# A change to a kernel

A Trainium2 kernel in raw Bass for eight cores. Each change is traced through the code before it is run; then its result is given, and at the end why.

## The inputs

From the reference program:

~~~python
kernel_name = 'mk_seq_preln_d1_jaxref_2048_8db6a9'
def setup_inputs(seed: int = 0):
    np.random.seed(seed)
    _w = jnp.asarray
    def _L0_attn_setup():
        import jax, jax.numpy as jnp
        import numpy as np
        HIDDEN = 2048
        NUM_HEADS = 16
        NUM_KV_HEADS = 16
        QK_NOPE = 128
        QK_ROPE = 64
        HEAD_DIM = QK_NOPE + QK_ROPE
        V_HEAD = 128
        KV_LORA = 512
        Q_LORA = 1536
        EPS = 1e-06
        def rmsnorm(x, w):
            var = jnp.mean(x * x, axis=-1, keepdims=True)
            return x * jax.lax.rsqrt(var + EPS) * w
        key = jax.random.key(seed)
        ks = jax.random.split(key, 8)
        s = lambda fan_in: 1.0 / np.sqrt(fan_in)
        return {'hidden_states': jax.random.normal(ks[0], (2, 2048, HIDDEN), jnp.float32), 'q_a_w': jax.random.normal(ks[1], (HIDDEN, Q_LORA), jnp.float32) * s(HIDDEN), 'q_a_ln_w': jnp.ones((Q_LORA,), jnp.float32), 'q_b_w': jax.random.normal(ks[2], (Q_LORA, NUM_HEADS * HEAD_DIM), jnp.float32) * s(Q_LORA), 'kv_a_w': jax.random.normal(ks[3], (HIDDEN, KV_LORA + NUM_KV_HEADS * QK_ROPE), jnp.float32) * s(HIDDEN), 'kv_a_ln_w': jnp.ones((KV_LORA,), jnp.float32), 'kv_b_w': jax.random.normal(ks[4], (KV_LORA, NUM_KV_HEADS * (QK_NOPE + V_HEAD)), jnp.float32) * s(KV_LORA), 'o_w': jax.random.normal(ks[5], (NUM_HEADS * V_HEAD, HIDDEN), jnp.float32) * s(NUM_HEADS * V_HEAD)}
    _L0_attn_in = _L0_attn_setup()
    def _L0_ffn_setup():
        import jax, jax.numpy as jnp
        import numpy as np
        TOPK = 2
        key = jax.random.key(seed)
        ks = jax.random.split(key, 6)
        B, T, H, S, r, ad = (2, 4096, 2048, 32, 16, 32)
        h = jax.random.normal(ks[0], (B, T, H), dtype=jnp.float32)
        Wr = jax.random.normal(ks[1], (S, H), dtype=jnp.float32) * 0.02
        U = jax.random.normal(ks[2], (S, H, r), dtype=jnp.float32) * 0.02
        V = jax.random.normal(ks[3], (S, r, H), dtype=jnp.float32) * 0.02
        attr = jax.random.normal(ks[4], (S, ad), dtype=jnp.float32) * 0.02
        Wa = jax.random.normal(ks[5], (1, ad), dtype=jnp.float32) * 0.02
        return {'h': h, 'Wr': Wr, 'U': U, 'V': V, 'attr': attr, 'Wa': Wa}
    _L0_ffn_in = _L0_ffn_setup()
    _d = {
        "L0_attn_hidden_states": _L0_attn_in["hidden_states"],
        "L0_attn_q_a_w": _L0_attn_in["q_a_w"],
        "L0_attn_q_a_ln_w": _L0_attn_in["q_a_ln_w"],
        "L0_attn_q_b_w": _L0_attn_in["q_b_w"],
        "L0_attn_kv_a_w": _L0_attn_in["kv_a_w"],
        "L0_attn_kv_a_ln_w": _L0_attn_in["kv_a_ln_w"],
        "L0_attn_kv_b_w": _L0_attn_in["kv_b_w"],
        "L0_attn_o_w": _L0_attn_in["o_w"],
        "L0_ffn_Wr": _L0_ffn_in["Wr"],
        "L0_ffn_U": _L0_ffn_in["U"],
        "L0_ffn_V": _L0_ffn_in["V"],
        "L0_ffn_attr": _L0_ffn_in["attr"],
        "L0_ffn_Wa": _L0_ffn_in["Wa"],
    }
    _x0 = _d["L0_attn_hidden_states"]
    _d["L0_attn_hidden_states"] = jax.random.normal(jax.random.fold_in(jax.random.key(seed), 1), (8, 2048, 2048), dtype=_x0.dtype)
    del _x0
    return _d
~~~

## The kernel

This version passes the check below. Parts that the changes do not touch are left out, as marked.

~~~python
import math
import contextlib
import numpy as np
import ml_dtypes
import concourse.bass as bass
import concourse.mybir as mybir
from concourse.bass_utils import run_bass_kernel_spmd
F32 = mybir.dt.float32
BF16 = mybir.dt.bfloat16
AX = mybir.AxisListType.X
ALU = mybir.AluOpType
ACT = mybir.ActivationFunctionType
T = 2048
D = 2048
NH = 16
DN = 128
DR = 64
DV = 128
QL = 1536
KL = 512
NE = 32
RK = 16
NTC = T // 128
SCALE = float(np.float32(1.0) / np.sqrt(np.float32(DN + DR)))
O_ID = 0
# ... lines 26 to 52 stand in the diff
P_VA = 50176
P_WR = 88576
P_AT = 25600
P_H2 = 66560
P_H2T = 68608
P_Z = 72704
P_ZT = 73728
# ... lines 60 to 70 stand in the diff
F_MX = 4560
F_T4 = 4562
# ... lines 73 to 76 left out
F_NB = 4575
F_RZ = 4577
NF = 4592
NX = 5
NA = 4
# ... lines 82 to 91 stand in the diff
        "at_st1", "at_st2", "o_pe", "x2_ev", "at_in0",
        "at_in1", "at_in2", "at_in3", "xr_in0", "xr_in1", "xr_in2", "xr_in3",
        "xr_in4", "out_st0", "out_st1", "out_st2", "out_st3", "out_st4",
# ... lines 95 to 102 stand in the diff
        return big.rearrange("p (f t) -> p f t", t=stride)[:, :, 0:w]
    pad = stride - w
    big = arena[:, base - pad: base - pad + n * stride]
    return big.rearrange("p (f t) -> p f t", t=stride)[:, :, pad:stride]
# ... lines 107 to 110 left out
def proj_groups(h):
    pair = (h + 1) // 2
    qr = [("qr", pair, t) for t in ((0, 1) if h % 2 else (2, 3))] if pair < NH // 2 else []
    if h == 0:
        qr = [("qr", 0, t) for t in range(4)]
    kn = [("kn", h, t) for t in range(4)]
    qn = [("qn", h, t) for t in range(4)]
    v = [("v", h, t) for t in range(4)]
    nk, nq = [("nk", h, 0)], [("nq", h, 0)]
    order = kn + qn[:1] + nk + qn[1:] + qr + v[:1] + nq + v[1:]
# ... lines 121 to 128 left out
def fill_table(h):
# ... lines 130 to 138 left out
    done = spent = 0
    at = 0
    for n in range(LAST_FILL + 1):
        spent += own[n]
        goal = total * (n + 1) / (LAST_FILL + 1)
        while todo and (spent + done < goal or n == LAST_FILL):
            num, kind, whose, part, size, ns = todo[0]
# ... lines 146 to 155 left out
NQ_STEP = [next(n for n in range(NS) for p in FILL[h][n] if p[1] == "nq" and p[5] == p[6])
           if h + 1 < NH else None for h in range(NH)]
def ow_at(k):
    return A_OW + 2048 * k if k < 12 else 33792 + 2048 * (k - 12)
# ... lines 160 to 167 stand in the diff
    ow = nc.dram_tensor("ow", [NH * DV, D], F32, kind="ExternalInput").ap()
    wrt = nc.dram_tensor("wrt", [128, 16 * NE], F32, kind="ExternalInput").ap()
    ua = nc.dram_tensor("ua", [128, 16 * NE * RK], F32, kind="ExternalInput").ap()
    va = nc.dram_tensor("va", [128, 4 * D], F32, kind="ExternalInput").ap()
# ... lines 172 to 176 left out
    kr_spill = nc.dram_tensor("kr_spill", [NH * DR, T], BF16, kind="Internal").ap()
    attn_spill = nc.dram_tensor("attn_spill", [T, NH * DV], BF16, kind="Internal").ap()
# ... lines 179 to 182 left out
    with contextlib.ExitStack() as es:
        AB = es.enter_context(nc.sbuf_tensor("AB", [128, NB], BF16))
        AF = es.enter_context(nc.sbuf_tensor("AF", [128, NF], F32))
        PS = es.enter_context(nc.psum_tensor("PS", [128, 4096], F32))
        S = {n: es.enter_context(nc.semaphore(n)) for n in SEMS}
        def B(off, w, p0=0, p1=128):
            return AB[p0:p1, off:off + w]
        def F(off, w, p0=0, p1=128):
            return AF[p0:p1, off:off + w]
        def PB(b, o=0, w=512, p0=0, p1=128):
# ... lines 193 to 198 stand in the diff
            return XRING[c % NX][:, 512 * g:512 * g + 512]
        def PBH(b, o=0, w=1024):
            return PS[:, 512 * b:512 * b + 512].bitcast(BF16)[:, o:o + w]
        def ST(i):
            return AF[:, F_ST + i: F_ST + i + 1]
# ... lines 204 to 207 left out
        def sync_program(e):
            e.dma_start(B(O_ID, 128), ident_h).then_inc(S["const"], 16)
            e.dma_start(B(O_KEEP, 128), keep_h).then_inc(S["const"], 16)
# ... lines 211 to 229 stand in the diff
                    sync_load_kr(e, h + 1)
                for qg in range(4):
                    n = 4 * h + qg
                    e.wait_ge(S["at_ev"], n + 1)
                    dst = attn_spill[512 * qg:512 * qg + 512, 128 * h:128 * (h + 1)].rearrange(
# ... lines 235 to 237 left out
            for b in range(NAT):
                e.wait_ge(S[f"at_st{b}"], 16 * len(range(b, 4 * NH, NAT)))
# ... lines 240 to 254 left out
                        sync_load_x(e, c + NX)
            for b in range(NX):
# ... lines 257 to 262 stand in the diff
            dst = B(P_AT + 2048 * (c % NA), 2048).rearrange("p (f t) -> p f t", t=128)
            e.dma_start_transpose(dst, attn_spill[128 * c:128 * (c + 1), :]).then_inc(
                S[f"at_in{c % NA}"], 16)
        def sync_load_x(e, c):
            e.dma_start(XRING[c % NX], x[128 * c:128 * (c + 1), :]).then_inc(
                S[f"xr_in{c % NX}"], 16)
# ... lines 269 to 283 stand in the diff
                    S["wow"], 16)
            for h in range(NH):
                if h + 2 < NH:
                    e.wait_ge(S["pj_pe"], G_BASE[h + 1])
                    pool_load_head(e, h + 2)
                if h == NH - 1:
                    e.wait_ge(S["pj_pe"], G_BASE[NH])
                    for k in range(12, 16):
                        e.dma_start(B(ow_at(k), 2048), ow[128 * k:128 * (k + 1), :]).then_inc(
                            S["wow"], 16)
                    e.dma_start(B(P_WR, 512), wrt).then_inc(S["wffn"], 16)
                    for k in range(2):
                        e.dma_start(B(P_UA + 4096 * k, 4096),
                                    ua[:, 4096 * k:4096 * (k + 1)]).then_inc(S["wffn"], 16)
                    for k in range(2):
                        e.dma_start(B(P_VA + 4096 * k, 4096),
                                    va[:, 4096 * k:4096 * (k + 1)]).then_inc(S["wffn"], 16)
                for n, (qg, j, r) in enumerate(STEPS):
                    if j >= 4 * qg:
                        st = NS * h + n
                        e.wait_ge(S["exp_act"], st + 1)
# ... lines 305 to 368 stand in the diff
            for h in range(NH):
                for n in range(NS):
                    st = NS * h + n
                    if st + 1 < NS * NH:
# ... lines 373 to 378 left out
            e.wait_ge(S["wow"], 256)
            e.wait_ge(S["at_ev"], 4 * NH)
            for i in range(NTC + 3):
                pe_out_step(e, i)
        def pe_out_step(e, i):
            if i < NTC:
                e.wait_ge(S[f"at_in{i % NA}"], 16 * (i // NA + 1))
            if i == 1:
                e.wait_ge(S["wffn"], 16 * 5)
# ... lines 388 to 440 left out
        def pe_proj(e, num, kind, whose, part, first, end, size):
            bank = 6 + num % 2
            b = whose % 2
            if first == 0:
                if num >= 2:
                    e.wait_ge(S["pj_ev"], num - 1)
                if kind in ("kn", "v"):
                    e.wait_ge(S[f"wkv{b}"], 16 * (whose // 2 + 1))
                elif kind == "qn":
                    e.wait_ge(S[f"wq{b}"], 16 * (whose // 2 + 1))
                elif kind == "qr":
                    e.wait_ge(S[f"wr{b}"], 16 * (whose // 2 + 1))
                else:
# ... lines 454 to 470 stand in the diff
                else:
                    rope, t = divmod(k, 4)
                    ones = O_ONE + 32 * (1 + b) if rope and kind == "nq" else O_ONE
                    m = e.matmul(PB(bank, 0, 512, 32 * t, 32 * t + 32), B(ones, 32),
# ... lines 475 to 478 left out
        def pe_scores(e, st):
# ... lines 480 to 482 left out
            if n == 0:
                e.wait_ge(S["pj_ev"], place(h, "nq") + 1)
# ... lines 485 to 490 left out
            e.matmul(PB(st % 2, o, w), B(A_KR + 2048 * b + 128 * j, 128),
                     B(A_QR + 2048 * ((h // 2) % 2) + q0, w), start=False, stop=True,
                     skip_group_check=True).then_inc(S["s_pe"], 1)
        def pe_pv(e, st):
# ... lines 495 to 498 left out
            if n == 0:
                e.wait_ge(S["pj_ev"], G_BASE[h + 1])
# ... lines 501 to 504 left out
            order = [*range(r + 1, 4), r] if masked else range(4)
            opened = set()
            for i in order:
                if masked and i == r:
                    e.wait_ge(S["mask_rdy"], 16 * h + j + 1)
                m = e.matmul(PB(2 + 2 * (gen % 2) + i // 2, 129 * (i % 2), 129),
                             B(p + 128 * i, 128), B(A_V + 2112 * (h % 2) + 132 * j, 129),
                             start=(j == 0 and i // 2 not in opened), stop=False,
# ... lines 513 to 589 stand in the diff
            for h in range(NH):
                for n in range(NS):
                    st = NS * h + n
                    for num, kind, whose, part, _, end, size in FILL[h][n]:
                        if end == size:
                            dve_proj(e, num, kind, whose, part)
# ... lines 596 to 598 left out
                        dve_gen(e, st - 1)
# ... lines 600 to 605 stand in the diff
                    if g == 0:
                        e.wait_ge(S[f"xr_in{i % NX}"], 16 * (i // NX + 1))
                    e.wait_ge(S["o_pe"], 4 * i + g + 1)
                    e.tensor_add(XR(i, g), PB((4 * i + g) % 3), XR(i, g)).then_inc(S["x2_ev"], 1)
                if i >= 3:
                    c = i - 3
                    e.wait_ge(S["out_pe"], 4 * c + g + 1)
                    e.scalar_tensor_tensor(XR(c, g), PB(3), ST(S_F0 + c % 3), XR(c, g),
                                           ALU.mult, ALU.add).then_inc(S["out_ev"], 1)
                if i < NTC:
                    e.drain()
                    e.bn_stats(F(F_BN + 6 * g, 6), XR(i, g))
            if i < NTC:
                e.drain()
                e.bn_aggr(F(F_ST + S_MEAN, 2), F(F_BN, 24))
                e.drain()
                e.tensor_scalar(ST(S_VARR), ST(S_VAR), 1e-5, None, ALU.add).then_inc(
# ... lines 623 to 628 left out
            if 1 <= i <= NTC:
# ... lines 630 to 646 left out
                e.scalar_tensor_tensor(ga, em, 1.0, F(F_AWB, 32), ALU.mult, ALU.mult,
                                       accum_out=ST(S_GA))
                if c >= 2:
                    e.wait_ge(S["zt_pe"], c - 1)
                e.drain()
# ... lines 652 to 654 left out
                e.tensor_tensor(z, hu, em.unsqueeze(2).to_broadcast([128, NE, RK]),
                                ALU.mult).then_inc(S["z_rdy"], 1)
        def dve_proj(e, num, kind, whose, part):
            bank = 6 + num % 2
            b = whose % 2
            e.wait_ge(S["pj_pe"], num + 1)
            if kind in ("nk", "nq"):
                e.tensor_reduce(F(F_MX + (kind == "nk"), 1), PB(bank), AX, ALU.max).then_inc(
# ... lines 663 to 666 left out
            if kind == "v":
# ... lines 668 to 674 stand in the diff
                    if h >= 1:
                        e.wait_ge(S["pj_pe"], place(h - 1, "nq") + 1)
                    dve_squares(e, A_KN + 2048 * (h % 2), A_KR + 2048 * (h % 2))
# ... lines 678 to 680 left out
        def dve_squares(e, nope, rope):
            e.drain()
            e.tensor_tensor(B(A_SQ, 2048), B(nope, 2048), B(nope, 2048), ALU.mult)
            e.tensor_tensor(B(A_SQ + 2048, 2048), B(rope, 2048), B(rope, 2048),
                            ALU.mult).then_inc(S["sq_rdy"], 1)
        def dve_bound(e):
            e.drain()
            for q in range(4):
                e.tensor_copy(F(F_T4 + 2 * q, 2, 0, 32), F(F_MX, 2, 32 * q, 32 * q + 32))
            e.drain()
            e.tensor_reduce(F(F_M2, 2, 0, 32),
                            F(F_T4, 8, 0, 32).rearrange("p (g c) -> p c g", c=2), AX, ALU.max)
            e.drain()
            e.tensor_tensor(F(F_PR, 1, 0, 32), F(F_M2, 1, 0, 32), F(F_M2 + 1, 1, 0, 32),
                            ALU.mult).then_inc(S["bp_rdy"], 1)
# ... lines 696 to 701 left out
        def dve_gen(e, st):
# ... lines 703 to 712 left out
            e.drain()
            e.tensor_tensor(
                B(A_AT + 512 * (gen % NAT), 512).rearrange("p (b i v) -> p b i v", b=2, v=128),
# ... lines 716 to 746 stand in the diff
                for n, (qg, j, r) in enumerate(STEPS):
# ... lines 748 to 752 left out
                    e.activation(B(A_P + 512 * (st % NP) + o, w), PB(st % 2, o, w), ACT.Exp,
                                 bias=F(F_NB + h % 2, 1), scale=SCALE).then_inc(S["exp_act"], 1)
# ... lines 755 to 758 left out
        def act_bound(e, h):
            e.wait_ge(S["bp_rdy"], h + 1)
            e.activation(F(F_LR, 1, 0, 32), F(F_PR, 1, 0, 32), ACT.Ln, bias=0.0,
                         scale=1.0).then_inc(S["bl_act"], 1)
            e.wait_ge(S["bl_act"], h + 1)
            e.activation(F(F_RT2, 1, 0, 32), F(F_LR, 1, 0, 32), ACT.Exp, bias=0.0,
                         scale=0.5).then_inc(S["bs_act"], 1)
        def act_out_step(e, i):
# ... lines 767 to 788 left out
            if 1 <= i <= NTC:
                e.wait_ge(S["m8_rdy"], i)
                e.activation(F(F_ESB, 32), PB(7, 0, NE), ACT.Exp, bias=ST(S_NEGM1), scale=1.0,
                             accum_out=ST(S_ZR)).then_inc(S["re_act"], 1)
# ... lines 793 to 809 left out
def rows_in(w):
    k = w.shape[0] // 128
# ... lines 812 to 819 stand in the diff
        2, 1, 0, 3)).reshape(NH // 2, 128, QL)
    kvb = np.asarray(inputs["L0_attn_kv_b_w"], dtype=f32).reshape(4, 128, NH, 2, 128)
    kvb = np.ascontiguousarray(kvb.transpose(2, 1, 3, 0, 4)).reshape(NH, 128, 1024)
    ow = np.ascontiguousarray(inputs["L0_attn_o_w"], dtype=f32)
    wrt = rows_in(np.asarray(inputs["L0_ffn_Wr"], dtype=f32).T)
    ua = rows_in(np.asarray(inputs["L0_ffn_U"], dtype=f32).transpose(1, 0, 2).reshape(D, NE * RK))
    va = rows_in(np.asarray(inputs["L0_ffn_V"], dtype=f32).reshape(NE * RK, D))
    attrt = np.ascontiguousarray(np.asarray(inputs["L0_ffn_attr"], dtype=f32).T)
# ... lines 828 to 834 stand in the diff
    x = np.ascontiguousarray(np.asarray(inputs["L0_attn_hidden_states"], dtype=np.float32))
# ... lines 836 to 843 left out
~~~

## The check

Each version is built for the chip and then run in the instruction-level simulator with its race detector on. The run must end, and the outputs must be finite and agree with the reference within bounds. A version can fail by a data race, a semaphore race, a deadlock, NaN or inf, wrong values, a read of memory that it has not written, or a refusal by the build. The simulator fills memory that was never written with NaN and refuses most reads of bytes that still belong to an earlier tile.

## Change 1, to the kernel above

~~~diff
--- before.py
+++ after.py
@@ -26,27 +26,31 @@
 O_ATTRB = 656
 O_WAB = 128
 O_ONE = 576
+O_ONEF = 256
 O_KEEP = 864
 O_LN1 = 1024
 O_QLAT = 33792
-O_WBIG = 58368
-O_LN1T = 82944
-O_QLT = 84992
-O_TRB = 86528
 O_KVLAT = 88576
 NB = 96768
 A_OW = 1024
-A_WQ = 25600
-A_WR = 28672
-A_WKV = 31744
+A_W0 = 66560
+A_W1 = 25600
+A_SQ = 29696
 A_QN = 58368
 A_QR = 62464
-A_KN = 66560
-A_V = 70656
-A_KR = 74880
-A_SQ = 78976
+A_KN = 70656
+A_V = 74752
+A_KR = 78976
 A_P = 83072
 A_AT = 86144
+L_W = 58368
+L_X = 64512
+L_H = 72704
+L_KR = 72704
+L_SQ = 76800
+L_QACC = 80896
+L_KVACC = 84992
+L_LOG = 87040
 NP = 6
 NAT = 3
 P_UA = 41984
@@ -60,11 +64,13 @@
 F_QLN = 128
 F_KVLN = 140
 F_ST = 144
+F_EPS = F_ST + 47
 F_ESB = F_ST + 48
 F_MASKF = F_ST + 80
 F_SC2 = F_ST + 112
 F_XB = 304
 F_X2S = 2352
+F_RQ = 2352
 F_BN = 4400
 F_RT = 4432
 F_AWB = 4528
@@ -82,10 +88,11 @@
 (S_SSUM, S_M, S_S2, S_VARR, S_RSTD, S_MX, S_NEGMS, S_Z, S_LNZ, S_B2,
  S_MEAN, S_VAR, S_NEGM1, S_ZR, S_S2G, S_DEN, S_REC, S_GA, S_F0, S_F1, S_F2,
  S_SB, S_SC, S_T0, S_T1) = range(25)
-SEMS = ("const", "small", "wqa", "wkva", "wow", "wffn",
-        "aw_act", "x_in", "ln_var", "ln_log", "ln_rstd", "ln_out",
-        "rms_var", "rms_log", "rms_rstd", "rms_out", "tr_pe", "tr_ev",
-        "qraw_pe", "qraw_ev", "kv_pe", "kv_ev", "kr_st", "consts",
+SEMS = ("const", "small", "wow", "wffn",
+        "aw_act", "x_in0", "x_in1", "x_in2", "x_in3", "ln_var", "ln_log", "ln_rstd", "ln_out",
+        "one_rdy", "ax_pe", "ax_ev", "u_pe", "u_ev", "usq", "uacc", "slog", "srstd",
+        "wa0", "wa1", "wa2", "wa3", "wa4", "wa5", "wb0", "wb1", "wb2",
+        "kr_st0", "kr_st1", "kr_st2", "kr_st3",
         "wq0", "wq1", "wr0", "wr1", "wkv0", "wkv1", "kr_in0", "kr_in1",
         "set_rdy", "pj_pe", "pj_ev", "sq_rdy", "bp_rdy", "bl_act", "bs_act",
         "bias_rdy", "s_pe", "exp_act", "mask_rdy", "pv_pe", "at_ev", "at_st0",
@@ -95,8 +102,43 @@
         "l2_var", "l2_log", "l2_rstd", "h2_rdy", "t2_pe", "t2_ev", "hu_pe",
         "m8_rdy", "re_act", "z_rdy", "zt_pe", "zt_ev", "out_pe", "out_ev",
         "awb_pe")
-TR_B = 7 * NTC
-TR_E = TR_B + 3 * NTC
+NE1 = 6
+NKV = 4
+NQ0 = 4
+NKR = 16
+NBLK = 24
+NU = 6
+NSQ = 4
+def unit_order():
+    first = [(0, n) for n in range(4)] + [(1, n) for n in range(4)]
+    first += [(0, 4), (0, 5), (1, 4), (1, 5)]
+    first += [(g, n) for g in (2, 3) for n in range(NE1)]
+    return first + [(g, n) for n in range(NE1, NBLK) for g in range(4)]
+UNITS = unit_order()
+UNIT = {u: i for i, u in enumerate(UNITS)}
+def aux_order():
+    def t(*cs):
+        return [("t", c, half) for c in cs for half in range(2)]
+    order = t(0, 1, 2, 3, 4) + [("kv", 0, 0)] + t(5, 6, 7) + [("kv", 1, 0)]
+    order += t(8, 9, 10, 11) + [("kv", 2, 0)] + t(12, 13, 14, 15) + [("kv", 3, 0)]
+    return order + [("q", g, 0) for g in range(4)]
+AUX = {a: i for i, a in enumerate(aux_order())}
+SUMS = {a: i for i, a in enumerate(a for a in aux_order() if a[0] != "t")}
+SQUARED = [u for u in UNITS if u[1] < NKR]
+SQ_AT = {u: i for i, u in enumerate(SQUARED)}
+ADDED = {u: i for i, u in enumerate(u for u in SQUARED if u[1] not in (0, NQ0))}
+def weight_at(n):
+    return O_QLAT + 2048 * (6 + n) if n < NE1 else L_W + 2048 * ((n - NE1) % 3)
+def weight_sem(n):
+    return f"wa{n}" if n < NE1 else f"wb{(n - NE1) % 3}"
+def weight_count(n):
+    return 16 if n < NE1 else 16 * ((n - NE1) // 3 + 1)
+def a_wkv(b):
+    return A_W1 if b else A_W0
+def a_wq(b):
+    return a_wkv(b) + 1024
+def a_wr(b):
+    return a_wkv(b) + 2560
 def strided_cols(arena, base, n, stride, w, limit=NB):
     if base + n * stride <= limit:
         big = arena[:, base: base + n * stride]
@@ -160,8 +202,7 @@
 def build():
     nc = bass.Bass("TRN2", target_bir_lowering=False)
     x = nc.dram_tensor("x", [T, D], F32, kind="ExternalInput").ap()
-    qa = nc.dram_tensor("qa", [D, QL], F32, kind="ExternalInput").ap()
-    kva = nc.dram_tensor("kva", [D, QL], F32, kind="ExternalInput").ap()
+    wab = nc.dram_tensor("wab", [NBLK, 128, 2048], F32, kind="ExternalInput").ap()
     qbn = nc.dram_tensor("qbn", [NH, 128, QL], F32, kind="ExternalInput").ap()
     qbr = nc.dram_tensor("qbr", [NH // 2, 128, QL], F32, kind="ExternalInput").ap()
     kvb = nc.dram_tensor("kvb", [NH, 128, 1024], F32, kind="ExternalInput").ap()
@@ -193,6 +234,7 @@
             return PS[p0:p1, 512 * b + o: 512 * b + o + w]
         def BF(off, w):
             return AB[:, off:off + 2 * w].bitcast(F32)
+        XIN = (F(F_XB, 2048), F(F_X2S, 2048), BF(L_X, 2048), BF(L_X + 4096, 2048))
         XRING = (F(F_XB, 2048), F(F_X2S, 2048), BF(89088, 2048), BF(A_QN, 2048),
                  BF(A_QR, 2048))
         def XR(c, g):
@@ -211,19 +253,19 @@
             e.dma_start(F(F_QLN, 12), qln).then_inc(S["const"], 16)
             e.dma_start(F(F_KVLN, 4), kvln).then_inc(S["const"], 16)
             for c in range(NTC):
-                if c >= 1:
-                    e.wait_ge(S["ln_out"], c)
-                e.dma_start(F(F_XB, 2048), x[128 * c:128 * (c + 1), :]).then_inc(S["x_in"], 16)
-            for c in range(NTC):
-                e.wait_ge(S["tr_ev"], TR_B + 3 * c + 2)
-                src = B(O_LN1T, 1024).rearrange("p (f t) -> p f t", t=128)
-                dst = kr_spill[0:1024, 128 * c:128 * (c + 1)].rearrange(
-                    "(f p) t -> p f t", p=128)
-                e.dma_start(dst, src).then_inc(S["kr_st"], 16)
-            e.wait_ge(S["kr_st"], 16 * NTC)
-            e.wait_ge(S["set_rdy"], 1)
-            sync_load_kr(e, 0)
-            sync_load_kr(e, 1)
+                if c >= 4:
+                    e.wait_ge(S["ln_out"], c - 3)
+                e.dma_start(XIN[c % 4], x[128 * c:128 * (c + 1), :]).then_inc(
+                    S[f"x_in{c % 4}"], 16)
+            for p in range(NH // 2):
+                for g in range(4):
+                    e.wait_ge(S["u_ev"], UNIT[g, NKR + p] + 1)
+                    e.dma_start(kr_spill[128 * p:128 * (p + 1), 512 * g:512 * (g + 1)],
+                                B(L_KR + 512 * g, 512)).then_inc(S[f"kr_st{g}"], 16)
+                if p == 1:
+                    e.wait_ge(S["set_rdy"], 1)
+                    sync_load_kr(e, 0)
+                    sync_load_kr(e, 1)
             for h in range(NH):
                 if 1 <= h < NH - 1:
                     e.wait_ge(S["s_pe"], NS * h)
@@ -257,6 +299,9 @@
                 e.wait_ge(S[f"out_st{b}"], 16 * len(range(b, NTC, NX)))
         def sync_load_kr(e, h):
             b = h % 2
+            if b == 0:
+                for g in range(4):
+                    e.wait_ge(S[f"kr_st{g}"], 16 * (h // 2 + 1))
             e.dma_start(B(A_KR + 2048 * b, 2048, 64 * b, 64 * b + 64),
                         kr_spill[64 * h:64 * h + 64, :]).then_inc(S[f"kr_in{b}"], 16)
         def sync_load_at(e, c):
@@ -269,15 +314,29 @@
         def gpsimd_program(e):
             e.dma_start(B(O_ATTRB, NE, 0, NE), attrt).then_inc(S["small"], 16)
             e.dma_start(B(O_WAB, 128, 0, NE), wac).then_inc(S["small"], 16)
-            for k in range(16):
-                e.dma_start(B(O_WBIG + 1536 * k, 1536),
-                            qa[128 * k:128 * (k + 1), :]).then_inc(S["wqa"], 16)
-            e.wait_ge(S["qraw_pe"], NTC)
-            for k in range(16):
-                e.dma_start(B(O_WBIG + 1536 * k, 1536),
-                            kva[128 * k:128 * (k + 1), :]).then_inc(S["wkva"], 16)
-            e.wait_ge(S["kv_pe"], NTC)
+            for n in range(4):
+                pool_load_block(e, n)
+            for n in range(4, NE1):
+                if n == 4:
+                    e.wait_ge(S["x_in3"], 16)
+                pool_load_block(e, n)
+            e.memset(BF(O_ONEF, 128), 1.0).then_inc(S["one_rdy"], 1)
+            for n in range(1, 4):
+                pool_add(e, 0, n)
+            e.wait_ge(S["x_in3"], 32)
+            for n in range(NE1, NE1 + 3):
+                pool_load_block(e, n)
+            for g, n in UNITS[4:4 * NE1]:
+                if n not in (0, NQ0):
+                    pool_add(e, g, n)
+            for n in range(NE1, NKR):
+                for g in range(4):
+                    pool_add(e, g, n)
+                pool_load_block(e, n + 3)
+            for n in range(NKR, NBLK - 3):
+                pool_load_block(e, n + 3)
             pool_load_head(e, 0)
+            e.wait_ge(S["u_pe"], len(UNITS))
             pool_load_head(e, 1)
             for k in range(12):
                 e.dma_start(B(ow_at(k), 2048), ow[128 * k:128 * (k + 1), :]).then_inc(
@@ -305,64 +364,91 @@
                         dg = B(A_P + 512 * (st % NP) + 128 * r, 128)
                         e.tensor_tensor(dg, dg, B(O_KEEP, 128), ALU.mult).then_inc(
                             S["mask_rdy"], 1)
+        def pool_load_block(e, n):
+            if n >= NE1 + 3:
+                e.wait_ge(S["u_pe"], UNIT[3, n - 3] + 1)
+            e.dma_start(B(weight_at(n), 2048), wab[n]).then_inc(S[weight_sem(n)], 16)
+        def pool_add(e, g, n):
+            u = g, n
+            e.wait_ge(S["usq"], SQ_AT[u] + 1)
+            acc = BF(L_KVACC + 1024 * (g % 2) if n < NQ0 else L_QACC + 1024 * g, 512)
+            e.tensor_tensor(acc, acc, BF(L_SQ + 1024 * (ADDED[u] % NSQ), 512), ALU.add).then_inc(
+                S["uacc"], 1)
         def pool_load_head(e, h):
             b = h % 2
-            e.dma_start(B(A_WKV + 1024 * b, 1024), kvb[h]).then_inc(S[f"wkv{b}"], 16)
-            e.dma_start(B(A_WQ + 1536 * b, 1536), qbn[h]).then_inc(S[f"wq{b}"], 16)
+            e.dma_start(B(a_wkv(b), 1024), kvb[h]).then_inc(S[f"wkv{b}"], 16)
+            e.dma_start(B(a_wq(b), 1536), qbn[h]).then_inc(S[f"wq{b}"], 16)
             for p in ((0,) if h == 0 else ((h + 1) // 2,) if h % 2 and h + 1 < NH else ()):
-                e.dma_start(B(A_WR + 1536 * (p % 2), 1536), qbr[p]).then_inc(
+                e.dma_start(B(a_wr(p % 2), 1536), qbr[p]).then_inc(
                     S[f"wr{p % 2}"], 16)
-        def pe_transposes(e, src_off, cnt, bank):
-            for i in range(cnt):
-                m = e.matmul(PB(bank, 128 * i, 128), B(src_off + 128 * i, 128), B(O_ID, 128),
-                             start=True, stop=True, skip_group_check=True)
-            m.then_inc(S["tr_pe"], 1)
-        def pe_lora(e, c, done):
+        def pe_ln_transposes(e, c):
+            e.wait_ge(S["ln_out"], c + 1)
+            for half in range(2):
+                a = AUX["t", c, half]
+                if a >= 2:
+                    e.wait_ge(S["ax_ev"], a - 1)
+                for k in range(8):
+                    m = e.transpose(PBH(a % 2, 128 * k, 128),
+                                    B(L_H + 2048 * (c % 2) + 1024 * half + 128 * k, 128),
+                                    B(O_ID, 128))
+                m.then_inc(S["ax_pe"], 1)
+        def pe_unit(e, g, n):
+            u = UNIT[g, n]
+            if n == 0:
+                e.wait_ge(S["ax_ev"], AUX["t", 4 * g + 3, 1] + 1)
+            if g == 0:
+                e.wait_ge(S[weight_sem(n)], weight_count(n))
+            if u >= NU:
+                e.wait_ge(S["u_ev"], u - NU + 1)
             for k in range(16):
-                for b in range(3):
-                    m = e.matmul(PB(b), B(O_LN1 + 2048 * k + 128 * c, 128),
-                                 B(O_WBIG + 1536 * k + 512 * b, 512),
-                                 start=(k == 0), stop=(k == 15), skip_group_check=True)
-            m.then_inc(done, 1)
+                m = e.matmul(PB(2 + u % NU), B(weight_at(n) + 128 * k, 128),
+                             B(O_LN1 + 2048 * k + 512 * g, 512),
+                             start=(k == 0), stop=(k == 15), skip_group_check=True)
+            m.then_inc(S["u_pe"], 1)
+        def pe_sum(e, kind, g):
+            a = AUX[kind, g, 0]
+            e.wait_ge(S["ax_ev"], a - 1)
+            e.wait_ge(S["uacc"], ADDED[g, NQ0 - 1 if kind == "kv" else NKR - 1] + 1)
+            acc = L_KVACC + 1024 * (g % 2) if kind == "kv" else L_QACC + 1024 * g
+            e.matmul(PB(a % 2), BF(O_ONEF, 128), BF(acc, 512), start=True, stop=True,
+                     skip_group_check=True).then_inc(S["ax_pe"], 1)
         def tensor_program(e):
             e.wait_ge(S["small"], 32)
             e.matmul(PB(7, 0, NE), B(O_WAB, 128, 0, NE), B(O_ATTRB, NE, 0, NE),
                      start=True, stop=True).then_inc(S["awb_pe"], 1)
             e.wait_ge(S["const"], 64)
             e.wait_ge(S["aw_act"], 1)
-            for c in range(NTC):
-                n = 7 * c
-                e.wait_ge(S["ln_out"], c + 1)
+            for c in range(4):
+                pe_ln_transposes(e, c)
+            for n in range(4):
+                pe_unit(e, 0, n)
+            pe_ln_transposes(e, 4)
+            e.wait_ge(S["one_rdy"], 1)
+            pe_sum(e, "kv", 0)
+            for c in range(5, 8):
+                pe_ln_transposes(e, c)
+            for n in range(4):
+                pe_unit(e, 1, n)
+            pe_unit(e, 0, 4)
+            pe_sum(e, "kv", 1)
+            pe_unit(e, 0, 5)
+            pe_unit(e, 1, 4)
+            pe_unit(e, 1, 5)
+            for g in (2, 3):
+                for c in range(4 * g, 4 * g + 4):
+                    pe_ln_transposes(e, c)
+                for n in range(5):
+                    pe_unit(e, g, n)
+                pe_sum(e, "kv", g)
+                pe_unit(e, g, 5)
+            for n in range(NE1, NBLK):
                 for g in range(4):
-                    if c >= 1 or g >= 2:
-                        e.wait_ge(S["tr_ev"], n if g == 0 else n + g - 1)
-                    pe_transposes(e, O_LN1T + 512 * g, 4, 3 if g % 2 == 0 else 7)
-                if c == 0:
-                    e.wait_ge(S["wqa"], 256)
-                e.wait_ge(S["tr_ev"], n + 4)
-                if c >= 1:
-                    e.wait_ge(S["qraw_ev"], c)
-                pe_lora(e, c, S["qraw_pe"])
-                e.wait_ge(S["rms_out"], c + 1)
-                for g in range(3):
-                    e.wait_ge(S["tr_ev"], n + 4 + g - 1)
-                    pe_transposes(e, O_QLT + 512 * g, 4, 3 if g % 2 == 0 else 7)
-            e.wait_ge(S["wkva"], 256)
-            e.wait_ge(S["qraw_ev"], NTC)
-            pe_lora(e, 0, S["kv_pe"])
-            for c in range(NTC):
-                n = TR_B + 3 * c
-                e.wait_ge(S["kv_ev"], c + 1)
-                if c + 1 < NTC:
-                    pe_lora(e, c + 1, S["kv_pe"])
-                e.wait_ge(S["tr_ev"], n)
-                pe_transposes(e, O_TRB, 4, 3)
-                pe_transposes(e, O_TRB + 512, 4, 7)
-                e.wait_ge(S["rms_out"], NTC + c + 1)
-                e.wait_ge(S["tr_ev"], n + 1)
-                pe_transposes(e, O_QLT, 4, 3)
+                    pe_unit(e, g, n)
+                if n == NKR:
+                    for g in range(4):
+                        pe_sum(e, "q", g)
             e.wait_ge(S["set_rdy"], 1)
-            e.wait_ge(S["tr_ev"], TR_E)
+            e.wait_ge(S["u_ev"], len(UNITS))
             for num, (kind, whose, part, size, _) in enumerate(GROUPS[0]):
                 pe_proj(e, num, kind, whose, part, 0, size, size)
             pe_scores(e, 0)
@@ -454,17 +540,17 @@
                     e.wait_ge(S["sq_rdy"], 2 * whose + (1 if kind == "nk" else 2))
             for k in range(first, end):
                 if kind == "kn":
-                    m = e.matmul(PB(bank), B(A_WKV + 1024 * b + 128 * k, 128),
+                    m = e.matmul(PB(bank), B(a_wkv(b) + 128 * k, 128),
                                  B(O_KVLAT + 2048 * k + 512 * part, 512),
                                  start=(k == 0), stop=(k == size - 1), skip_group_check=True)
                 elif kind == "v":
                     t, kk = divmod(k, 4)
                     m = e.matmul(PB(bank, 128 * t, 128),
                                  B(O_KVLAT + 2048 * kk + 128 * (4 * part + t), 128),
-                                 B(A_WKV + 1024 * b + 512 + 128 * kk, 128),
+                                 B(a_wkv(b) + 512 + 128 * kk, 128),
                                  start=(k == 0), stop=(k == size - 1), skip_group_check=True)
                 elif kind in ("qn", "qr"):
-                    w = (A_WQ if kind == "qn" else A_WR) + 1536 * b
+                    w = a_wq(b) if kind == "qn" else a_wr(b)
                     m = e.matmul(PB(bank), B(w + 128 * k, 128),
                                  B(O_QLAT + 2048 * k + 512 * part, 512),
                                  start=(k == 0), stop=(k == size - 1), skip_group_check=True)
@@ -513,77 +599,76 @@
                              skip_group_check=True)
                 opened.add(i // 2)
             m.then_inc(S["pv_pe"], 1)
-        def dve_ln(e, idx, src, dst):
-            e.reduce_sum(ST(S_SSUM), src, axis=AX)
+        def dve_ln_pair(e, c):
+            for i in (c, c + 1):
+                e.wait_ge(S[f"x_in{i % 4}"], 16 * (i // 4 + 1))
+                for g in range(4):
+                    e.bn_stats(F(F_BN + 6 * g, 6), XIN[i % 4][:, 512 * g:512 * g + 512])
+                e.drain()
+                e.bn_aggr(F(F_T4 + 2 * (i % 2), 2), F(F_BN, 24))
+                e.drain()
+                e.tensor_scalar(ST(S_F0 + i % 2), F(F_T4 + 2 * (i % 2) + 1, 1), 1e-5, None,
+                                ALU.add).then_inc(S["ln_var"], 1)
+            for i in (c, c + 1):
+                e.wait_ge(S["ln_rstd"], i + 1)
+                if i >= 2:
+                    e.wait_ge(S["ax_pe"], AUX["t", i - 2, 1] + 1)
+                e.tensor_scalar(B(L_H + 2048 * (i % 2), 2048), XIN[i % 4],
+                                F(F_T4 + 2 * (i % 2), 1), ST(S_T0 + i % 2),
+                                ALU.subtract, ALU.mult).then_inc(S["ln_out"], 1)
+        def dve_kv_out(e, g):
+            e.wait_ge(S["srstd"], SUMS["kv", g, 0] + 1)
+            for n in range(4):
+                e.scalar_tensor_tensor(B(O_KVLAT + 2048 * n + 512 * g, 512),
+                                       PB(2 + UNIT[g, n] % NU), F(F_KVLN + n, 1),
+                                       BF(L_KVACC + 1024 * (g % 2), 512),
+                                       ALU.mult, ALU.mult).then_inc(S["u_ev"], 1)
+        def dve_q_out(e, g, n):
+            u = UNIT[g, n]
+            e.wait_ge(S["u_pe"], u + 1)
+            e.wait_ge(S["usq"], SQ_AT[g, n] + 1)
+            e.tensor_scalar_mul(B(O_QLAT + 2048 * (n - NQ0) + 512 * g, 512), PB(2 + u % NU),
+                                F(F_QLN + n - NQ0, 1)).then_inc(S["u_ev"], 1)
+        def dve_kr_out(e, g, n):
+            u = UNIT[g, n]
+            e.wait_ge(S["u_pe"], u + 1)
+            if n > NKR:
+                e.wait_ge(S[f"kr_st{g}"], 16 * (n - NKR))
+            e.tensor_copy(B(L_KR + 512 * g, 512), PB(2 + u % NU)).then_inc(S["u_ev"], 1)
+        def vector_program(e):
+            e.memset(F(F_EPS, 1), 1e-6)
             e.drain()
-            e.tensor_scalar_mul(ST(S_M), ST(S_SSUM), 1.0 / D)
-            e.drain()
-            e.scalar_tensor_tensor(B(O_TRB, 2048), src, ST(S_M), src, ALU.subtract, ALU.mult,
-                                   accum_out=ST(S_S2))
-            e.drain()
-            e.tensor_scalar(ST(S_VARR), ST(S_S2), 1.0 / D, 1e-5, ALU.mult, ALU.add).then_inc(
-                S["ln_var"], 1)
-            e.wait_ge(S["ln_rstd"], idx + 1)
-            e.tensor_scalar(dst, src, ST(S_M), ST(S_RSTD), ALU.subtract, ALU.mult).then_inc(
-                S["ln_out"], 1)
-        def dve_rms(e, idx, src, n, dst):
-            e.drain()
-            e.scalar_tensor_tensor(B(O_TRB, n), src, 1.0, src, ALU.mult, ALU.mult,
-                                   accum_out=ST(S_SB))
-            e.drain()
-            e.tensor_scalar(ST(S_SC), ST(S_SB), 1.0 / n, 1e-6, ALU.mult, ALU.add).then_inc(
-                S["rms_var"], 1)
-            e.wait_ge(S["rms_rstd"], idx + 1)
-            e.tensor_scalar_mul(dst, src, ST(S_LNZ)).then_inc(S["rms_out"], 1)
-        def dve_tr_out(e, n, dst, bank, cnt):
-            e.wait_ge(S["tr_pe"], n + 1)
-            e.tensor_copy(dst, PB(bank, 0, 128 * cnt)).then_inc(S["tr_ev"], 1)
-        def dve_tr_scaled(e, n, dst, bank, w):
-            e.wait_ge(S["tr_pe"], n + 1)
-            for i in range(4):
-                m = e.tensor_scalar_mul(B(dst + 2048 * i, 128), PB(bank, 128 * i, 128),
-                                        F(w + i, 1))
-            m.then_inc(S["tr_ev"], 1)
-        def vector_program(e):
             e.wait_ge(S["const"], 64)
-            e.wait_ge(S["x_in"], 16)
-            dve_ln(e, 0, F(F_XB, 2048), B(O_LN1T, 2048))
-            for c in range(NTC):
+            dve_ln_pair(e, 0)
+            dve_ln_pair(e, 2)
+            dve_ln_pair(e, 4)
+            dve_kv_out(e, 0)
+            dve_ln_pair(e, 6)
+            dve_ln_pair(e, 8)
+            dve_kv_out(e, 1)
+            dve_q_out(e, 0, 4)
+            dve_q_out(e, 0, 5)
+            dve_ln_pair(e, 10)
+            dve_q_out(e, 1, 4)
+            dve_q_out(e, 1, 5)
+            dve_ln_pair(e, 12)
+            dve_kv_out(e, 2)
+            dve_q_out(e, 2, 4)
+            dve_ln_pair(e, 14)
+            dve_q_out(e, 2, 5)
+            dve_kv_out(e, 3)
+            dve_q_out(e, 3, 4)
+            dve_q_out(e, 3, 5)
+            for n in range(NE1, NKR):
                 for g in range(4):
-                    dve_tr_out(e, 7 * c + g,
-                               strided_cols(AB, O_LN1 + 8192 * g + 128 * c, 4, 2048, 128),
-                               3 if g % 2 == 0 else 7, 4)
-                if c + 1 < NTC:
-                    e.wait_ge(S["x_in"], 16 * (c + 2))
-                    dve_ln(e, c + 1, F(F_XB, 2048), B(O_LN1T, 2048))
-                e.wait_ge(S["qraw_pe"], c + 1)
-                e.tensor_copy(F(F_X2S, QL), PS[:, 0:QL]).then_inc(S["qraw_ev"], 1)
-                dve_rms(e, c, F(F_X2S, QL), QL, B(O_QLT, QL))
-                for g in range(3):
-                    dve_tr_scaled(e, 7 * c + 4 + g, O_QLAT + 8192 * g + 128 * c,
-                                  3 if g % 2 == 0 else 7, F_QLN + 4 * g)
-            for c in range(NTC):
-                n = TR_B + 3 * c
-                e.wait_ge(S["kv_pe"], c + 1)
-                e.tensor_copy(B(O_TRB, 512), PB(1))
-                e.tensor_copy(B(O_TRB + 512, 512), PB(2))
-                e.tensor_copy(F(F_X2S, KL), PB(0)).then_inc(S["kv_ev"], 1)
-                if c >= 1:
-                    e.wait_ge(S["kr_st"], 16 * c)
-                dve_tr_out(e, n, B(O_LN1T, 512), 3, 4)
-                dve_tr_out(e, n + 1, B(O_LN1T + 512, 512), 7, 4)
-                dve_rms(e, NTC + c, F(F_X2S, KL), KL, B(O_QLT, 512))
-                dve_tr_scaled(e, n + 2, O_KVLAT + 128 * c, 3, F_KVLN)
-            e.memset(B(O_ONE, 32), 1.0)
-            e.memset(B(O_ONE + 32, 64), 0.0)
-            e.drain()
-            e.memset(B(O_ONE + 32, 32, 0, 64), 1.0)
-            e.memset(B(O_ONE + 64, 32, 64, 128), 1.0)
-            e.memset(B(A_KR, 2048, 64, 128), 0.0)
-            e.memset(B(A_KR + 2048, 2048, 0, 64), 0.0)
-            e.memset(strided_cols(AB, A_V + 128, 16, 132, 1), 1.0)
-            e.memset(strided_cols(AB, A_V + 2112 + 128, 16, 132, 1), 1.0).then_inc(
-                S["set_rdy"], 1)
+                    dve_q_out(e, g, n)
+            for g in range(4):
+                dve_kr_out(e, g, NKR)
+            e.wait_ge(S["srstd"], 8)
+            dve_settings(e)
+            for n in range(NKR + 1, NBLK):
+                for g in range(4):
+                    dve_kr_out(e, g, n)
             for num, (kind, whose, part, _, _) in enumerate(GROUPS[0]):
                 dve_proj(e, num, kind, whose, part)
             dve_bias(e, 0)
@@ -600,6 +685,17 @@
             dve_gen(e, NS * NH - 1)
             for i in range(NTC + 3):
                 dve_out_step(e, i)
+        def dve_settings(e):
+            e.memset(B(O_ONE, 32), 1.0)
+            e.memset(B(O_ONE + 32, 64), 0.0)
+            e.drain()
+            e.memset(B(O_ONE + 32, 32, 0, 64), 1.0)
+            e.memset(B(O_ONE + 64, 32, 64, 128), 1.0)
+            e.memset(B(A_KR, 2048, 64, 128), 0.0)
+            e.memset(B(A_KR + 2048, 2048, 0, 64), 0.0)
+            e.memset(strided_cols(AB, A_V + 128, 16, 132, 1), 1.0)
+            e.memset(strided_cols(AB, A_V + 2112 + 128, 16, 132, 1), 1.0).then_inc(
+                S["set_rdy"], 1)
         def dve_out_step(e, i):
             for g in range(4):
                 if i < NTC:
@@ -668,7 +764,11 @@
                 dst = strided_cols(AB, A_V + 2112 * b + 528 * part, 4, 132, 128)
             else:
                 dst = B({"kn": A_KN, "qn": A_QN, "qr": A_QR}[kind] + 2048 * b + 512 * part, 512)
-            e.tensor_copy(dst, PB(bank)).then_inc(S["pj_ev"], 1)
+            if kind in ("qn", "qr"):
+                m = e.tensor_tensor(dst, PB(bank), F(F_RQ + 512 * part, 512), ALU.mult)
+            else:
+                m = e.tensor_copy(dst, PB(bank))
+            m.then_inc(S["pj_ev"], 1)
             for h in range(NH):
                 if num == place(h, "kn"):
                     e.wait_ge(S[f"kr_in{h % 2}"], 16 * (h // 2 + 1))
@@ -716,31 +816,101 @@
                 PV(gen)[:, :, :, 0:128],
                 F(F_RZ + 4 * (gen % 2), 4).rearrange("p (b i s) -> p b i s", b=2, s=1).to_broadcast(
                     [128, 2, 2, 128]), ALU.mult).then_inc(S["at_ev"], 1)
-        def act_ln(e, idx):
-            e.wait_ge(S["ln_var"], idx + 1)
-            e.activation(ST(S_T0), ST(S_VARR), ACT.Ln, bias=0.0, scale=1.0).then_inc(
-                S["ln_log"], 1)
-            e.wait_ge(S["ln_log"], idx + 1)
-            e.activation(ST(S_RSTD), ST(S_T0), ACT.Exp, bias=0.0, scale=-0.5).then_inc(
-                S["ln_rstd"], 1)
-        def act_rms(e, idx):
-            e.wait_ge(S["rms_var"], idx + 1)
-            e.activation(ST(S_T1), ST(S_SC), ACT.Ln, bias=0.0, scale=1.0).then_inc(
-                S["rms_log"], 1)
-            e.wait_ge(S["rms_log"], idx + 1)
-            e.activation(ST(S_LNZ), ST(S_T1), ACT.Exp, bias=0.0, scale=-0.5).then_inc(
-                S["rms_rstd"], 1)
+        def act_ln(e, c):
+            e.wait_ge(S["ln_var"], c + 1)
+            e.activation(ST(S_T0 + c % 2), ST(S_F0 + c % 2), ACT.Ln, bias=0.0,
+                         scale=1.0).then_inc(S["ln_log"], 1)
+            e.wait_ge(S["ln_log"], c + 1)
+            e.activation(ST(S_T0 + c % 2), ST(S_T0 + c % 2), ACT.Exp, bias=0.0,
+                         scale=-0.5).then_inc(S["ln_rstd"], 1)
+        def act_ln_out(e, c):
+            for half in range(2):
+                a = AUX["t", c, half]
+                e.wait_ge(S["ax_pe"], a + 1)
+                e.activation(strided_cols(AB, O_LN1 + 16384 * half + 128 * c, 8, 2048, 128),
+                             PBH(a % 2).rearrange("p (f t) -> p f t", t=128),
+                             ACT.Copy).then_inc(S["ax_ev"], 1)
+        def act_square(e, g, n):
+            u = UNIT[g, n]
+            e.wait_ge(S["u_pe"], u + 1)
+            if n == 0:
+                if g >= 2:
+                    e.wait_ge(S["u_ev"], UNIT[g - 2, 3] + 1)
+                dst = BF(L_KVACC + 1024 * (g % 2), 512)
+            elif n == NQ0:
+                dst = BF(L_QACC + 1024 * g, 512)
+            else:
+                i = ADDED[g, n]
+                if i >= NSQ:
+                    e.wait_ge(S["uacc"], i - NSQ + 1)
+                dst = BF(L_SQ + 1024 * (i % NSQ), 512)
+            e.activation(dst, PB(2 + u % NU), ACT.Square).then_inc(S["usq"], 1)
+        def act_scale(e, kind, g):
+            a, i = AUX[kind, g, 0], SUMS[kind, g, 0]
+            e.wait_ge(S["ax_pe"], a + 1)
+            e.activation(BF(L_LOG, 512), PB(a % 2), ACT.Ln, bias=F(F_EPS, 1),
+                         scale=1.0 / (KL if kind == "kv" else QL)).then_inc(S["ax_ev"], 1)
+            e.wait_ge(S["ax_ev"], a + 1)
+            dst = BF(L_KVACC + 1024 * (g % 2), 512) if kind == "kv" else F(F_RQ + 512 * g, 512)
+            e.activation(dst, BF(L_LOG, 512), ACT.Exp, bias=0.0, scale=-0.5).then_inc(
+                S["srstd"], 1)
         def scalar_program(e):
             e.wait_ge(S["awb_pe"], 1)
             e.activation(F(F_AWB, NE), PB(7, 0, NE), ACT.Sigmoid, bias=0.0,
                          scale=1.0).then_inc(S["aw_act"], 1)
-            act_ln(e, 0)
-            for c in range(NTC):
-                if c + 1 < NTC:
-                    act_ln(e, c + 1)
-                act_rms(e, c)
-            for c in range(NTC):
-                act_rms(e, NTC + c)
+            for c in range(2):
+                act_ln(e, c)
+            for c in range(2):
+                act_ln_out(e, c)
+            for c in range(2, 4):
+                act_ln(e, c)
+            for c in range(2, 4):
+                act_ln_out(e, c)
+            for n in range(4):
+                act_square(e, 0, n)
+            for c in range(4, 6):
+                act_ln(e, c)
+            act_ln_out(e, 4)
+            act_scale(e, "kv", 0)
+            act_ln_out(e, 5)
+            for c in range(6, 8):
+                act_ln(e, c)
+            for c in range(6, 8):
+                act_ln_out(e, c)
+            for c in range(8, 10):
+                act_ln(e, c)
+            for n in range(4):
+                act_square(e, 1, n)
+            act_square(e, 0, 4)
+            act_scale(e, "kv", 1)
+            act_square(e, 0, 5)
+            for c in range(10, 12):
+                act_ln(e, c)
+            act_square(e, 1, 4)
+            act_square(e, 1, 5)
+            for c in range(8, 10):
+                act_ln_out(e, c)
+            for c in range(10, 12):
+                act_ln_out(e, c)
+            for c in range(12, 14):
+                act_ln(e, c)
+            for n in range(5):
+                act_square(e, 2, n)
+            act_scale(e, "kv", 2)
+            for c in range(14, 16):
+                act_ln(e, c)
+            act_square(e, 2, 5)
+            for c in range(12, 16):
+                act_ln_out(e, c)
+            for n in range(5):
+                act_square(e, 3, n)
+            act_scale(e, "kv", 3)
+            act_square(e, 3, 5)
+            for n in range(NE1, NKR):
+                for g in range(4):
+                    act_square(e, g, n)
+            for g in range(4):
+                act_scale(e, "q", g)
             act_bound(e, 0)
             for h in range(NH):
                 e.wait_ge(S["bias_rdy"], h + 1)
@@ -812,8 +982,11 @@
     return np.ascontiguousarray(w.reshape(k, 128, -1).transpose(1, 0, 2)).reshape(128, -1)
 def prep_inputs(inputs):
     f32 = np.float32
-    qa = np.ascontiguousarray(inputs["L0_attn_q_a_w"], dtype=f32)
-    kva = np.ascontiguousarray(inputs["L0_attn_kv_a_w"], dtype=f32)
+    qa = np.asarray(inputs["L0_attn_q_a_w"], dtype=f32)
+    kva = np.asarray(inputs["L0_attn_kv_a_w"], dtype=f32)
+    wab = np.concatenate([kva[:, :KL], qa, kva[:, KL:]], axis=1)
+    wab = np.ascontiguousarray(wab.reshape(16, 128, NBLK, 128).transpose(2, 1, 0, 3)).reshape(
+        NBLK, 128, 2048)
     qb = np.asarray(inputs["L0_attn_q_b_w"], dtype=f32).reshape(12, 128, NH, DN + DR)
     qbn = np.ascontiguousarray(qb[..., :DN].transpose(2, 1, 0, 3)).reshape(NH, 128, QL)
     qbr = np.ascontiguousarray(qb[..., DN:].reshape(12, 128, NH // 2, 2 * DR).transpose(
@@ -828,7 +1001,7 @@
     wac = np.ascontiguousarray(np.asarray(inputs["L0_ffn_Wa"], dtype=f32)[0][:, None].repeat(128, 1))
     qln = np.ascontiguousarray(np.asarray(inputs["L0_attn_q_a_ln_w"], dtype=f32).reshape(12, 128).T)
     kvln = np.ascontiguousarray(np.asarray(inputs["L0_attn_kv_a_ln_w"], dtype=f32).reshape(4, 128).T)
-    return dict(qa=qa, kva=kva, qbn=qbn, qbr=qbr, kvb=kvb, ow=ow, wrt=wrt,
+    return dict(wab=wab, qbn=qbn, qbr=qbr, kvb=kvb, ow=ow, wrt=wrt,
                 ua=ua, va=va, attrt=attrt, wac=wac, qln=qln, kvln=kvln)
 def kernel(**inputs):
     shared = prep_inputs(inputs)
~~~

### Trace

1. Hunks in diff order.
- Constants: arenas L_*, A_W0 and A_W1 are added; A_SQ, A_KN, A_V and A_KR move. F_EPS and F_RQ are added.
- SEMS: x_in0..3, kr_st0..3, wa*, wb*, usq, uacc and others replace the old names.
- Order tables: UNITS (96), AUX (40), ADDED, weight_at and a_wkv/a_wq/a_wr.
- build: `wab` replaces qa/kva; XIN has four slots.
- Sync: x ring, kr stores per (p, g), kr loads after p == 1.
- Pool: block loads, square adds, head loads.
- PE: transposes on banks 0/1, units on banks 2..7, ones-matmul sums.
- DVE: bn LayerNorm in pairs, kv/q/kr evacuations, settings moved earlier, q projections multiplied by F_RQ.
- ACT: squares, scales, transposed copies.
- Host: wab packing.

2. Address map in bf16 columns. LN1 1024..33792, QLAT 33792..58368, L_W 58368..64512, L_X 64512..72704, L_H 72704..76800, L_KR 72704..74752, L_SQ 76800..80896, L_QACC 80896..84992, L_KVACC 84992..87040, L_LOG 87040..88064, KVLAT 88576..96768. For attention: W0 66560..70656, KN 70656..74752, V 74752..78976, KR 78976..83072, W1 25600..29696, SQ 29696..33792. KN slot 1 starts at 70656 + 2048 = 72704, which is exactly L_KR. That overlap needs an order; step 8 takes it up.

3. PE order against the tables. PE runs (0,0..3), (1,0..3), (0,4), (0,5), (1,4), (1,5), then g = 2, 3 with n 0..5, then n 6..23 by g, which is UNITS. AUX gives kv0 = 10, kv1 = 17, kv2 = 26, kv3 = 35 and q = 36..39; PE and ACT visit them in that order. Bank a % 2 is reused after `e.wait_ge(S["ax_ev"], a - 1)`, meaning item a-2 is evacuated. Unit banks: u = 6 waits u_ev 1 and u = 95 waits u_ev 90, and DVE increments in UNITS order. ACT and DVE both read a unit bank, but dve_q_out waits `usq` and dve_kv_out waits `srstd`, so bank reads do not collide.

4. Can the first phase deadlock? PE (1,2) needs u_ev 1 from dve_kv_out(0). DVE reaches that after ln_pair(4), which needs act_ln(4), which follows squares (0,0..3), which need only weights 0..3 and chunks 0..3. ln_pair(10)'s outputs wait for t8 and t9; PE reaches t8 after (1,5), u = 11, needing u_ev 6 from kv_out(1), already issued, and ACT reaches ln_out 8 after act_ln(11), fed by variances DVE makes before it waits for t8. ln_pair(14) waits for t12 and t13, reached after (2,5), u = 17, needing u_ev 12, already given. Unit (3,5), u = 23, needs u_ev 18, which q_out(2,5) supplies. No cycle appears.

5. Weight rings. Block 9 reuses block 6's slot after u_pe UNIT[3,6] + 1; wb0 then asks 32. Blocks 0..5 occupy QLAT 6..11, overwritten by q_out n = 10..15, whose u_pe waits lie beyond every unit with n < 6. One DMA is in flight per semaphore, because each reload follows the PE wait on the earlier load. For x, chunk c waits ln_out c-3, which is chunk c-4 consumed.

6. Squares and scales. L_SQ slot i % 4 waits uacc i-3. L_KVACC reuse for g = 2 waits u_ev 4, after kv_out(0). F_EPS is set and drained before ln_var 1, which ACT waits for long before act_scale. Exp reads L_LOG after `e.wait_ge(S["ax_ev"], a + 1)`. F_RQ shares F_X2S, idle by then since ln_out 14 (chunk 13, the slot's last) precedes; the out-phase x loads follow the at_st waits. LayerNorm temporaries T0/T1 and F0/F1 are rewritten only after ln_rstd or a later ln_var. All hold.

7. Settings and heads. dve_settings writes KR and V columns over L_SQ, L_QACC and L_H's second slot. `e.wait_ge(S["srstd"], 8)` places it after all q scales, hence after all adds, sums and transposes. Head 0's weights land on L_X after u_pe of units in group 3, past all LayerNorm reads. Head 1's weights and the ow loads, on LN1, wait u_pe 96. These close.

8. L_KR against KN slot 1. The sync queue stores `B(L_KR + 512 * g, 512)` to kr_spill for p = 0..7, each raising kr_st{g} by 16, so the last store (p = 7, n = 23) brings 128. Who waits for 128? dve_kr_out waits `16 * (n - NKR)`; for n = 23 that is 112, covering the store of n = 22 only. sync_load_kr waits `16 * (h // 2 + 1)` for even h: 16 for h = 0, 32 for h = 2, and 128 only at h = 14. The names kr_st0..3 are new, so no unchanged line left out can wait for them.

9. When does DVE write those bytes next? dve_proj for kn, head 1, targets `A_KN + 2048 * b + 512 * part` = 72704 + 512 * part with b = 1, the same columns as L_KR + 512 * g. Groups of head 1 run in FILL[0], kn first, during head 0's steps. Before that, DVE has waited kr_in0 for head 0, but that load was issued after p == 1 with a wait of 16. The head 1 load likewise sits before stores p = 2..7. sync_load_kr(2) waits s_pe NS, beyond head 0. PE and Pool waits never touch kr_st.

10. Could queue order rescue it? The stores are issued on sync before later attention stores, but the Trainium skill's DMA page states that two DMAs through one engine are not ordered and that only the completion semaphore tells a DMA has finished. Besides, the first kn write of head 1 comes before any later DMA of that queue is waited for. The DMA reads of p = 7 and the DVE writes of head 1's kn parts, four pairs, are therefore unordered. Long projection work between them makes damaged values unlikely, yet no semaphore orders them.

11. Head 0's kn uses 70656..72704, L_X only, long consumed; W0 ends at 70656. Host packing: wab[n][p, 128k + j] is column 128n + j of row 128k + p, with kv first, then q, then rope, matching NQ0 and NKR. Values look right.

12. Weighing: ordering elsewhere closes, and the arithmetic and schedule show no hang. The missing wait for kr_st{g} = 128 before head 1's keys overwrite L_KR exists on every schedule, so the forecast is a data race reported between the last kr_spill stores and the DVE copy into A_KN slot 1.

Verdict before the run: it fails with a data race (chance of passing: 12 in 100).

### Result

The version failed with a data race.

~~~text
RaceCondition: Single-core race (core 0)
READ(AB) without proper synchronization with prior op WRITE(AB) which is Pool instruction #14, but this READ is only synchronized with Pool instructions through #4.
Prior Instruction I-441 :  PL TensorTensor out=[dt.float32@AB_set+42496:[[48384, 128], [1, 512]]] in=[dt.float32@AB_set+42496:[[48384, 128], [1, 512]], dt.float32@AB_set+38400:[[48384, 128], [1, 512]]] op=AluOpType.add  update:S[uacc]++1
Current Instruction I-443 :  PL TensorTensor out=[dt.float32@AB_set+42496:[[48384, 128], [1, 512]]] in=[dt.float32@AB_set+42496:[[48384, 128], [1, 512]], dt.float32@AB_set+38912:[[48384, 128], [1, 512]]] op=AluOpType.add  update:S[uacc]++1
~~~

## Trying a fix

Both instructions are Pool adds. The fp32 offset 42496 is bf16 column 84992, `L_KVACC` for g = 0; 38400 and 38912 are columns 76800 and 77824, `L_SQ` slots 0 and 1. So I-441 is `pool_add(e, 0, 1)` and I-443 is `pool_add(e, 0, 2)`, which reads the sum that I-441 writes. `pool_add` waits only for ACT's `usq`; I-441 raises `uacc`, but Pool never waits for it. The message confirms that: synchronized through #4, not #14. The change set this off with the in-place `e.tensor_tensor(acc, acc, ...)`. Every add needs the earlier adds complete; `ADDED[u]` counts them in Pool's order, so one wait cures all accumulators. The different race of steps 8 and 9 remains: DVE must await `kr_st0` to `kr_st3` at 128 before `A_KN` slot 1 overwrites `L_KR`.

~~~diff
--- before.py
+++ after.py
@@ -372,4 +372,6 @@
             u = g, n
             e.wait_ge(S["usq"], SQ_AT[u] + 1)
+            if ADDED[u] > 0:
+                e.wait_ge(S["uacc"], ADDED[u])
             acc = BF(L_KVACC + 1024 * (g % 2) if n < NQ0 else L_QACC + 1024 * g, 512)
             e.tensor_tensor(acc, acc, BF(L_SQ + 1024 * (ADDED[u] % NSQ), 512), ALU.add).then_inc(
@@ -672,4 +674,6 @@
             for num, (kind, whose, part, _, _) in enumerate(GROUPS[0]):
                 dve_proj(e, num, kind, whose, part)
+            for g in range(4):
+                e.wait_ge(S[f"kr_st{g}"], 16 * (NBLK - NKR))
             dve_bias(e, 0)
             for h in range(NH):
~~~

Add number `ADDED[u]` now starts after exactly that many completed adds, and Pool visits them in table order, so no wait is circular. The eight stores per `kr_st{g}` give 128; sync issues them after `u_ev` and `set_rdy`, both raised before DVE's new waits, and head 0's groups do not touch `L_KR`. No space is added. A further fault in the large rewrite or against left-out lines remains the main risk, so passing is likely rather than certain. Chance of passing: 76 in 100.

The patched version failed with a data race.

~~~text
RaceCondition: Single-core race (core 0)
WRITE(AB) without proper synchronization with prior op READ(AB) which is Activation instruction #139, but this WRITE is only synchronized with Activation instructions through #138.
Prior Instruction I-16671 : ACT Activation out=[dt.float32@AF_set+2352:[[4592, 128], [1, 512]]] in=[dt.float32@AB_set+43520:[[48384, 128], [1, 512]], 0, -0.5, 0] func=ActivationFunctionType.Exp  update:S[srstd]++1
Current Instruction I-16673 : ACT Activation out=[dt.float32@AB_set+43520:[[48384, 128], [1, 512]]] in=[dt.float32@PS_set+512:[[4096, 128], [1, 512]], dt.float32@AF_set+191:[[4592, 128], [1, 1]], 0.0006510416666666666, 0] func=ActivationFunctionType.Ln  update:S[ax_ev]++1
~~~

### A second try, on top of the first

The first fault is gone, and one that it hid now shows. I-16671 is the `Exp` of `act_scale(e, "q", 0)`: it reads fp32 offset 43520, column 87040 or `L_LOG`, writes `F_RQ` at 2352 and raises `srstd`. I-16673 is the `Ln` of `act_scale(e, "q", 1)`: it reads PSUM bank 1 (`AUX` 37), scales by 1/1536 and overwrites the same `L_LOG`. ACT awaited `ax_ev` for the preceding `Ln`, #138, but nothing for `Exp` #139, as the message says. The change's single `L_LOG` for back-to-back q scales set this off; between kv scales, other waits intervene. Each `Ln` must wait for the earlier `Exp` instructions. `SUMS` counts them in ACT's order, so waiting for `srstd` at `i` cures all three q overwrites without another buffer.

~~~diff
--- before.py
+++ after.py
@@ -852,4 +852,6 @@
         def act_scale(e, kind, g):
             a, i = AUX[kind, g, 0], SUMS[kind, g, 0]
+            if i > 0:
+                e.wait_ge(S["srstd"], i)
             e.wait_ge(S["ax_pe"], a + 1)
             e.activation(BF(L_LOG, 512), PB(a % 2), ACT.Ln, bias=F(F_EPS, 1),
~~~

The wait makes the preceding `Exp` complete before `L_LOG` is rewritten, and every awaited count comes from an earlier ACT instruction, so it cannot close a cycle. Other rewrites in ACT close: `L_SQ` by `uacc`, `L_KVACC` by `u_ev`, T0 and T1 by `ln_var`. The message lies at the end of the first phase, so the attention handover is where a further hidden fault could show; its printed overlaps appear ordered. Chance of passing: 80 in 100.

The patched version passed the check.

The run confirms that the version passes with all three waits; the patched version was not run on a chip. The patch cures both reported faults, but no run tested the `kr_st` hunk alone. "Every add needs the earlier adds complete" is too wide: an add needs only those into its own accumulator. "Each `Ln` must wait for the earlier `Exp` instructions" is also too wide as a need for a new wait: the kv `Ln` instructions and the first q `Ln` were already ordered through `u_ev` and `u_pe`, so only the last three q `Ln` instructions needed it. Counting all of the adds gives up possible overlap between accumulators, and the `kr_st` waits give up overlap of head 0's bias with the last stores.

## Why change 1 failed

The deciding rule comes from the messages: an instruction that reads bytes must be ordered after their earlier write, and one that overwrites bytes after their earlier read, even when both run on the same engine; on Pool and ScalarE issue order is not taken as that order. The first report applies it to a read after a write on Pool, the second to a write after a read on ScalarE.

Before the change Pool had no accumulating adds. The ScalarE temporaries were protected through DVE: `act_rms` waited for `rms_var`, which DVE raised for the next chunk only after it had waited for `rms_rstd` of the one before.

Chip: both adds start at partition 0 over 128 partitions, so each Q7 core rereads only partitions that it wrote. The Trainium skill's GPSIMD page warns of reading what a different core wrote, so for the Pool pair this is likely the checker only.

The trace in hindsight. The trace forecast a data race by another cause than those reported: the last `kr_spill` stores against head 1's keys. The reported pairs are two Pool adds and then two ScalarE instructions.

Step 6 ends "All hold", which is false twice. It checked the `L_SQ` slots but never `pool_add`'s read of `acc` after the previous add's write. It checked that `Exp` reads `L_LOG` after its own `Ln`, but not that the next `Ln` overwrites `L_LOG` after that `Exp`. Step 12's "ordering elsewhere closes" is false for the same reasons.

Steps 8 and 9 hold in what they count: column 72704, and 112 against 128. Step 9's place for head 1's keys rests partly on left-out `FILL` lines.

That forecast race stands in the printed code but was not run to a report. The patched version does not have it: it waits `16 * (NBLK - NKR)`, 128, on each `kr_st` before `dve_bias(e, 0)`.

To carry over. When a raw Bass change adds an SBUF accumulator that one engine updates in place by successive instructions, check that each update is ordered after the previous update, by a semaphore wait of its own, through other waits or by an explicit drain, and not only after the producer of its new input. For one scratch buffer that an engine rewrites in turn, check also that each rewrite is ordered, by waits or an explicit drain, after the last read, even a read by the same engine.
